# A change to a kernel

A Trainium2 kernel in raw Bass. Each change is traced through the code before it is run; then its result is given, and at the end why.

## The inputs

From the reference program:

~~~python
kernel_name = 'mk_perceiver_d1_seqx_r4_9545d5'
~~~

The reference program's inputs, by name, type and shape:

~~~text
x: float32 [2, 256, 256]
ctx_512: float32 [2, 4096, 128]
L0_xattn_Wq: float32 [256, 256]
L0_xattn_bq: float32 [256]
L0_xattn_Wk: float32 [128, 256]
L0_xattn_bk: float32 [256]
L0_xattn_Wv: float32 [128, 256]
L0_xattn_bv: float32 [256]
L0_xattn_Wo: float32 [256, 256]
L0_xattn_bo: float32 [256]
L0_attn_Wqkv_w: float32 [768, 256]
L0_attn_Wqkv_b: float32 [768]
L0_attn_proj: float32 [24, 16]
L0_attn_out_w: float32 [256, 256]
L0_attn_out_b: float32 [256]
L0_ffn_qw: float32 [256, 256]
L0_ffn_qb: float32 [256]
L0_ffn_kw: float32 [256, 64]
L0_ffn_kb: float32 [64]
L0_ffn_vw: float32 [256, 64]
L0_ffn_vb: float32 [64]
L0_ffn_ow: float32 [256, 256]
L0_ffn_ob: float32 [256]
L0_ffn_gate_w: float32 [256, 8]
L0_ffn_w1: float32 [8, 256, 512]
L0_ffn_w2: float32 [8, 512, 256]
L0_ffn_norm1_w: float32 [256]
L0_ffn_norm2_w: float32 [256]
~~~

## The kernel

This version passes the check below. Parts that the changes do not touch are left out, as marked.

~~~python
from contextlib import ExitStack
import concourse.bass as bass
from concourse import mybir
F32 = mybir.dt.float32
BF16 = mybir.dt.bfloat16
F16 = mybir.dt.float16
ALU = mybir.AluOpType
ACT = mybir.ActivationFunctionType
AX = mybir.AxisListType
P = 128
B, L, D = 2, 256, 256
H, DH = 16, 16
NK, DC = 4096, 128
RT = B * L // P
KT = D // P
GH = 4
NG = B * H // GH
M = 24
E, FF, CAP = 8, 512, 160
TPB = NK // P
VW = DH + 1
SCALE = 0.25
QSLOT = "hmhmlh"
KSLOT = "hhmmhl"
# ... lines 25 to 53 stand in the diff
        if s == SPG * g - 3:
            out.append(("QT", g))
        if s == SPG * (g + 1) + 4:
            out.append(("OT", g))
# ... lines 58 to 64 stand in the diff
def build(nc, t_in, out, stop=None):
    with ExitStack() as ctx:
        def sb(name, shape, dt=F32):
            return ctx.enter_context(nc.sbuf_tensor(name, shape, dt))
        def sem(name):
            return ctx.enter_context(nc.semaphore(name))
        ps = ctx.enter_context(nc.psum_tensor("ps", [P, 8, 512], F32))
        identf = sb("identf", [P, P])
        identb = sb("identb", [P, P], BF16)
        onesf = sb("onesf", [P, P])
        X = sb("X", [P, RT, D])
        lnx = sb("lnx", [P, RT, D])
        lnT = sb("lnT", [P, KT, B * L])
# ... lines 78 to 82 left out
        wq = sb("wq", [P, KT, D])
        wo = sb("wo", [P, KT, D])
        wk = sb("wk", [P, D])
        wv = sb("wv", [P, D])
        bqr = sb("bqr", [1, D])
        bor = sb("bor", [1, D])
        bkc = sb("bkc", [P, 2])
        bvb = sb("bvb", [P, D])
        big = sb("big", [P, 2, GH, NK], BF16)
        stack = big
        ctxn = stack[:, 1, :, :].rearrange("p j n -> p (j n)").bitcast(F32).rearrange(
            "p (b t c) -> p b t c", b=B, c=DC)
        ctxT = sb("ctxT", [P, B, NK])
        kpt = sb("kpt", [P, 3, NK], BF16)
        kh, km, kl = kpt[:, 0, :], kpt[:, 1, :], kpt[:, 2, :]
        kparts = {"h": kh, "m": km, "l": kl}
        kr = sb("kr", [P, 2, 512])
        Vg = sb("Vg", [P, 2, TPB * GH * VW + 32 - VW])
        PT = sb("PT", [P, 3, GH * L])
        qf = lnx
        qpt = sb("qpt", [P, 3, RT, D], BF16)
        qh, qm, ql = qpt[:, 0], qpt[:, 1], qpt[:, 2]
        qparts = {"h": qh, "m": qm, "l": ql}
        Qg = sb("Qg", [P, 2, 2 * GH, P], BF16)
        QS = sb("QS", [P, 2, 2 * GH * P], BF16)
        QT = sb("QT", [P, 2, 2 * GH * P], BF16)
        mx = sb("mx", [P, 2, 2 * GH, 8])
        nm = sb("nm", [P, 2 * GH])
        nr = sb("nr", [P, 2 * GH])
        OTs = sb("OTs", [P, L])
        rec = sb("rec", [P, 2, GH])
        att = sb("att", [P, RT, D])
        ST = [ps[:, 0:2, :], ps[:, 2:4, :]]
# ... lines 116 to 126 stand in the diff
        s_var = sem("s_var")
        s_std = sem("s_std")
        s_ln = sem("s_ln")
        s_lnT = sem("s_lnT")
        s_lnTc = sem("s_lnTc")
        s_q = sem("s_q")
# ... lines 133 to 139 stand in the diff
        s_sm = sem("s_sm")
        s_red = sem("s_red")
        s_st = sem("s_st")
        s_exp = sem("s_exp")
        s_pv = sem("s_pv")
        s_acc = sem("s_acc")
        s_aux = sem("s_aux")
        s_auxd = sem("s_auxd")
        s_khd = sem("s_khd")
        s_kl = sem("s_kl")
        s_qg = sem("s_qg")
# ... lines 151 to 153 left out
        def link_dve(ins):
            count["dve"] += 1
            ins.then_inc(s_dve, 1)
            nc.vector.wait_ge(s_dve, count["dve"])
        def link_act(ins):
            count["act"] += 1
            ins.then_inc(s_act, 1)
            nc.scalar.wait_ge(s_act, count["act"])
        def link_pool(ins):
            count["pool"] += 1
            ins.then_inc(s_pool, 1)
            nc.gpsimd.wait_ge(s_pool, count["pool"])
        xin = t_in["x"].rearrange("b (r p) d -> p (b r) d", p=P)
        cin = t_in["ctx_512"].rearrange("b (p t) c -> p b t c", p=P)
# ... lines 168 to 185 left out
        QN = view(bigw, 0, [P, RT, H, P], BF16)
        KN = view(bigw, 4096, [P, RT, H, P], BF16)
        FQ = view(bigw, 8192, [P, RT, H, P], BF16)
        FK = view(bigw, 12288, [P, RT, H, P], BF16)
# ... lines 190 to 196 left out
        PG = view(kw_, 0, [P, 2, GH * L])
        As = view(kw_, 2048, [P, RT, H, VW])
        Gs = view(kw_, 3136, [P, RT, H, VW])
        xT = view(vgw, 0, [P, 2, KT, B * L])
        xsq = view(vgw, 2048, [P, 2, KT, B * L])
        KSg = view(vgw, 0, [P, 2, 2 * GH * P], BF16)
        FQT = view(vgw, 1024, [P, 2, 2 * GH * P], BF16)
        FKT = view(vgw, 2048, [P, 2, 2 * GH * P], BF16)
        FKLT = view(vgw, 3072, [P, 2, 2 * GH * P], BF16)
# ... lines 206 to 208 left out
        krw = kr.rearrange("p a n -> p (a n)")
        wraw = view(bigw, 0, [P, 8, D])
        woT2 = view(ptw, 2048, [P, KT, D])
        projb = view(ptw, 1024, [P, 2, 8 * M])
        OTg = view(ptw, 2560, [P, L])
        wn1 = view(ptw, 1024, [P, D])
        wn2 = view(ptw, 1280, [P, D])
        gate = view(ptw, 1536, [P, KT, E])
        lowb = view(ptw, 1600, [P, 2, P], BF16)
        maskq = view(krw, 0, [P, 2, L], F16)
        maskk = view(krw, 256, [P, 2, L], F16)
        wmask = view(krw, 512, [P, 2, L])
# ... lines 221 to 237 stand in the diff
                link_pool(pool.memset(identf[:, :], 0.0))
                link_pool(pool.affine_select(out=identf[:, :], in_=identf[:, :], compare_op=ALU.not_equal, fill=1.0,
# ... lines 240 to 252 stand in the diff
                act.dma_start(bor[:, :], t_in["L0_xattn_bo"].rearrange("(a n) -> a n", a=1)).then_inc(s_w1, 16)
                act.wait_ge(s_var, 1)
                act.activation(sd[:, :], ve[:, :], ACT.Sqrt).then_inc(s_std, 1)
# ... lines 256 to 271 stand in the diff
                    link_dve(dve.bn_stats(bst[:, R, :], X[:, R, :]))
                    link_dve(dve.bn_aggr(mv[:, R, :], bst[:, R, :]))
                dve.tensor_scalar(ve[:, :], mv[:, :, 1], 1e-5, None, ALU.add).then_inc(s_var, 1)
                dve.wait_ge(s_std, 1)
                link_dve(dve.reciprocal(rs[:, :], sd[:, :]))
# ... lines 277 to 292 stand in the diff
                pe.wait_ge(s_ln, RT)
                for k in range(KT):
# ... lines 295 to 347 stand in the diff
                            c = i % 8
                            pool.wait_ge(s_auxd, AUX_NO[kind, i] + 1)
                            sl = slice(512 * c, 512 * c + 512)
                            if i >= 8:
                                for par in range(2):
                                    pool.wait_ge(s_stack[par][c // 4], SPI * (i // 8))
# ... lines 354 to 379 stand in the diff
                    if 0 <= s < SEND:
                        act.wait_ge(s_st, s + 1)
                        if s >= 3:
                            act.wait_ge(s_pv, s - 2)
                        act.activation(PT[:, s % 3, :], ST[s % 2], ACT.Exp, scale=SCALE).then_inc(s_exp, 1)
                    if s > SPG and s % SPG == 1:
                        g = s // SPG - 1
                        act.wait_ge(s_pv, SPG * (g + 1))
                        if g >= 1:
                            act.wait_ge(s_auxd, AUX_NO["OT", g - 1] + 1)
                        act.activation(OTs[:, :], ACC[:, 0:L], ACT.Copy).then_inc(s_acc, 1)
                    for kind, i in aux_of(s):
                        if kind == "C":
                            act.wait_ge(s_aux, AUX_NO[kind, i] + 1)
                            act.activation(ctxT[:, 1, 512 * i:512 * i + 512], AUXB, ACT.Copy).then_inc(s_auxd, 1)
                        if kind == "K":
                            half, c = (i // 8) % 2, i % 8
                            act.wait_ge(s_aux, AUX_NO[kind, i] + 1)
                            if i >= 8:
                                for par in range(2):
                                    act.wait_ge(s_stack[par][c // 4], SPI * (i // 8))
                                    act.wait_ge(s_stackp[par][c // 4], PLI * (i // 8))
                            act.activation(kh[:, 512 * c:512 * c + 512], AUXB, ACT.Identity,
                                           bias=bkc[:, half:half + 1]).then_inc(s_khd, 1)
                        if kind == "V":
                            hf, v = divmod(i, 8)
                            act.wait_ge(s_aux, AUX_NO[kind, i] + 1)
                            for gg in range(2):
                                if hf >= 1:
                                    act.wait_ge(s_pv, SPG * (2 * hf - 2 + gg) + 4 * v + 4)
                                o = Vg[:, gg, 4 * v * GH * VW:(4 * v + 4) * GH * VW].rearrange(
                                    "p (t j d) -> p t j d", t=4, d=VW)
                                src = AUXB.rearrange("p (t g j d) -> p t g j d", t=4, g=2, d=DH)
                                ins = act.activation(o[:, :, :, 0:DH], src[:, :, gg], ACT.Copy)
                            ins.then_inc(s_auxd, 1)
# ... lines 415 to 427 stand in the diff
                            q = Qg[:, g % 2, :, :]
                            link_dve(dve.tensor_reduce(nm[:, :], mx[:, g % 2, :, :], AX.X, ALU.max, negate=True))
                            link_dve(dve.tensor_copy(q[:, :, SROWS], nm[:, :]))
                            link_dve(dve.tensor_tensor(nr[:, :], nm[:, :], q[:, :, SROWS], ALU.subtract))
                            link_dve(dve.tensor_copy(q[:, :, SROWS + 1], nr[:, :]))
                            dve.tensor_tensor(q[:, :, SROWS + 2], nr[:, :], q[:, :, SROWS + 1],
                                              ALU.subtract).then_inc(s_mp, 1)
# ... lines 435 to 441 stand in the diff
                            dve.scalar_tensor_tensor(out=kr[:, i % 2, :], in0=AUXB, scalar=bkc[:, half:half + 1],
                                                     in1=kh[:, 512 * c:512 * c + 512], op0=ALU.add,
                                                     op1=ALU.subtract).then_inc(s_auxd, 1)
                        if kind in ("QS", "QT"):
                            dve.wait_ge(s_aux, a + 1)
                            dve.tensor_copy((QS if kind == "QS" else QT)[:, i % 2, :],
                                            AUXB.bitcast(BF16)).then_inc(s_auxd, 1)
                        if kind == "OT":
                            b, hg = divmod(i, 4)
                            dve.wait_ge(s_aux, a + 1)
                            o = AUXB[:, 0:2 * P].rearrange("p (q j d) -> p q j d", q=2, d=32)
                            link_dve(dve.reciprocal(rec[:, :, :], o[:, :, :, DH]))
                            dst = att[:, 2 * b:2 * b + 2, 64 * hg:64 * hg + 64].rearrange("p q (j d) -> p q j d", d=DH)
                            for q in range(2):
                                ins = dve.tensor_tensor(dst[:, q], o[:, q, :, 0:DH],
                                                        rec[:, q, :].unsqueeze(2).broadcast_to([P, GH, DH]), ALU.mult)
# ... lines 458 to 464 stand in the diff
                        if s >= 2:
# ... lines 466 to 471 stand in the diff
                                           QT[0:MROWS, g % 2, L * j:L * j + L], start=True, stop=True)
                        mm.then_inc(s_st, 1)
                    if 2 <= s < SEND + 2:
                        g, t = divmod(s - 2, SPG)
                        pe.wait_ge(s_exp, s - 1)
                        if t == 0 and g >= 1:
                            pe.wait_ge(s_acc, g)
                        if t % 4 == 0:
                            pe.wait_ge(s_auxd, AUX_NO["V", 8 * (g // 2) + t // 4] + 1)
                        for j in range(GH):
                            v0 = (GH * t + j) * VW
                            mm = pe.matmul(ACC[32 * j:32 * j + 32, 0:L], Vg[:, g % 2, v0:v0 + 32],
                                           PT[:, (s - 2) % 3, L * j:L * j + L], start=(t == 0), stop=(t == SPG - 1))
                        mm.then_inc(s_pv, 1)
                    for n in units_of(s):
                        g, u = divmod(n, UPG)
# ... lines 488 to 500 stand in the diff
                        a = AUX_NO[kind, i]
                        if a:
                            pe.wait_ge(s_auxd, a)
                        if kind == "C":
                            if i % 2 == 0:
                                pe.wait_ge(s_ctx[4 + i // 2], 16)
                            for q in range(4):
                                mm = pe.transpose(AUXB[:, P * q:P * q + P], ctxn[:, 1, 4 * i + q, :], identf[:, :])
                        if kind == "K":
                            b, half = divmod(i // 8, 2)
                            c = i % 8
                            mm = pe.matmul(AUXB, wk[:, P * half:P * half + P], ctxT[:, b, 512 * c:512 * c + 512],
                                           start=True, stop=True)
                        if kind == "V":
                            b, half = divmod(i // 8, 2)
                            for q in range(4):
                                t = 4 * (i % 8) + q
                                mm = pe.matmul(AUXB[:, P * q:P * q + P], ctxT[:, b, P * t:P * t + P],
                                               wv[:, P * half:P * half + P], start=True, stop=True)
                        if kind in ("QS", "QT"):
                            pe.wait_ge(s_qg if kind == "QS" else s_mp, i + 1)
                            for r in range(2 * GH):
                                mm = pe.transpose(AUXB.bitcast(BF16)[:, P * r:P * r + P], Qg[:, i % 2, r, :],
                                                  identb[:, :])
                        if kind == "OT":
                            pe.wait_ge(s_acc, i + 1)
                            for q in range(2):
                                mm = pe.transpose(AUXB[:, P * q:P * q + P], OTs[:, P * q:P * q + P], identf[:, :])
                        mm.then_inc(s_aux, 1)
        def store_x(src):
            with nc.Block() as block:
                @block.sync
                def _(sp):
                    sp.dma_start(out.rearrange("b (r p) d -> p (b r) d", p=P), src).then_inc(s_out, 16)
                    sp.wait_ge(s_out, 16)
                    if stop in ("x1", "x2"):
                        sp.wait_ge(s_wl3, 128 if stop == "x2" else 112)
                        sp.wait_ge(s_wl4, 128)
# ... lines 539 to 585 left out
        def ln_dve(dve, n, eps):
# ... lines 587 to 589 left out
            dve.tensor_scalar(ve[:, :], mv[:, :, 1], eps, None, ALU.add).then_inc(s_var, 1)
            dve.wait_ge(s_std, n + 1)
            link_dve(dve.reciprocal(rs[:, :], sd[:, :]))
            for R in range(RT):
                dve.tensor_scalar(lnx[:, R, :], X[:, R, :], mv[:, R, 0:1], rs[:, R:R + 1],
                                  ALU.subtract, ALU.mult).then_inc(s_ln, 1)
# ... lines 596 to 603 left out
        def rows_T_act(act, n):
            for k in range(KT):
                act.wait_ge(s_lnT, KT * n + k + 1)
                act.activation(lnT[:, k, :], LB[k], ACT.Copy).then_inc(s_lnTc, 1)
        def project_pe(pe, n, w, brow):
            for R in range(RT):
# ... lines 610 to 612 left out
                pe.matmul(o, onesf[0:1, :], brow, start=False, stop=True).then_inc(s_op, 1)
# ... lines 614 to 619 left out
        with nc.Block() as block:
            @block.sync
            def _(sp):
                sp.dma_start(wraw[:, 0:6, :], t_in["L0_attn_Wqkv_w"].rearrange("(w p) k -> p w k", p=P)).then_inc(s_wl, 16)
                sp.dma_start(wraw[:, 6:8, :], t_in["L0_attn_out_w"].rearrange("(w p) k -> p w k", p=P)).then_inc(s_wl, 16)
                sp.dma_start(bqkv, t_in["L0_attn_Wqkv_b"].rearrange("(a n) -> a n", a=1)).then_inc(s_wl, 16)
                sp.dma_start(b_out2, t_in["L0_attn_out_b"].rearrange("(a n) -> a n", a=1)).then_inc(s_wl, 16)
                sp.dma_start(b_q3, t_in["L0_ffn_qb"].rearrange("(a n) -> a n", a=1)).then_inc(s_wl3, 16)
                sp.dma_start(b_o3, t_in["L0_ffn_ob"].rearrange("(a n) -> a n", a=1)).then_inc(s_wl3, 16)
                sp.dma_start(bkv[:, 0:64], t_in["L0_ffn_kb"].rearrange("(a n) -> a n", a=1)).then_inc(s_wl3, 16)
                sp.dma_start(bkv[:, 64:128], t_in["L0_ffn_vb"].rearrange("(a n) -> a n", a=1)).then_inc(s_wl3, 16)
                sp.dma_start(wq[:, :, :], t_in["L0_ffn_qw"].rearrange("(k p) n -> p k n", p=P)).then_inc(s_wl3, 16)
                kvw = t_in["L0_ffn_kw"].rearrange("(k p) n -> p k n", p=P)
                sp.dma_start(wk.rearrange("p (k n) -> p k n", k=4)[:, 0:2, :], kvw).then_inc(s_wl3, 16)
                sp.dma_start(wk.rearrange("p (k n) -> p k n", k=4)[:, 2:4, :],
                             t_in["L0_ffn_vw"].rearrange("(k p) n -> p k n", p=P)).then_inc(s_wl3, 16)
                for e in range(E):
                    sp.dma_start(w1[:, e, :, :], t_in["L0_ffn_w1"][e].rearrange("(k p) f -> p k f", p=P)).then_inc(s_wl4, 16)
                sp.wait_ge(s_cst2, 1)
                for j in range(8):
                    sp.dma_start(projb[DH * j:DH * j + DH, 0, M * j:M * j + M],
                                 t_in["L0_attn_proj"].rearrange("m d -> d m"),
                                 allow_slow_non_contiguous=True).then_inc(s_wp, 16)
            @block.gpsimd
            def _(pool):
# ... lines 645 to 668 left out
                pool.tensor_copy(identh[:, :], identf[:, :]).then_inc(s_cst2, 1)
                pool.wait_ge(s_wT, 8)
                pool.memset(QN[:, :, :, SROWS:P], 0.0).then_inc(s_b, 1)
                pool.memset(KN[:, :, :, SROWS:P], 1.0).then_inc(s_b, 1)
# ... lines 673 to 699 left out
            def _(act):
                rows_T_act(act, 1)
                for w in range(8):
                    act.wait_ge(s_wT, w + 1)
                    o = wqkvT[:, :, P * w:P * w + P] if w < 6 else woT2[:, :, P * (w - 6):P * (w - 6) + P]
                    act.activation(o, WB[w % 2][:, 0:2 * P].rearrange("p (k n) -> p k n", k=KT), ACT.Copy).then_inc(s_wTc, 1)
                ln_act(act, 1)
                rows_T_act(act, 2)
                for R in range(RT):
                    act.wait_ge(s_qkv, 2 * R + 1)
                    act.activation(QK[:, R, :], ps[:, 2 * (R % 2), :], ACT.Copy).then_inc(s_qkvc, 1)
# ... lines 711 to 713 left out
                    act.activation(V2[:, R, 0:H * VW].rearrange("p (h d) -> p h d", d=VW)[:, :, 0:DH],
                                   ps[:, 2 * (R % 2) + 1, 0:D].rearrange("p (h d) -> p h d", d=DH),
                                   ACT.Copy).then_inc(s_qkvc, 1)
                act.wait_ge(s_qkvc, 2 * RT)
                for side, T in enumerate((QN, KN)):
                    act.activation(T[:, :, :, 0:DH], QK[:, :, D * side:D * side + D].rearrange(
                        "p r (h d) -> p r h d", d=DH), ACT.Copy).then_inc(s_ph, 1)
                for n in range(4):
                    side, k = divmod(n, KT)
                    act.wait_ge(s_xt, n + 1)
                    act.activation(xsq[:, side, k, :], ps[:, 4 + n, :], ACT.Square).then_inc(s_sq, 1)
                for side, f in enumerate((fq, fk)):
                    act.wait_ge(s_fs, side + 1)
                    act.activation(f[:, :, :, :], f[:, :, :, :], ACT.Exp).then_inc(s_fe, 1)
            @block.vector
            def _(dve):
                dve.wait_ge(s_w1, 128)
                for R in range(RT):
                    ins = dve.tensor_tensor(att[:, R, :], att[:, R, :], bvb[:, :], ALU.add)
                ins.then_inc(s_attb, 1)
                residual_dve(dve, 0)
                ln_dve(dve, 1, 1e-5)
                dve.wait_ge(s_cst2, 3)
                sc = acc[:, 0:2, :]
                link_dve(dve.tensor_scalar(sc, maskk[:, :, :], 0.0, 0.25, ALU.is_equal, ALU.mult))
                link_dve(dve.tensor_tensor(wmask[:, :, :], wmask[:, :, :], sc, ALU.subtract))
                for n in range(4):
                    side, k = divmod(n, KT)
                    dve.wait_ge(s_sq, n + 1)
                    dve.tensor_scalar(xT[:, side, k, :], ps[:, 4 + n, :], 0.5, None, ALU.mult).then_inc(s_xtc, 1)
                for side, f in enumerate((fq, fk)):
                    for R in range(RT):
                        pf = ps[:, R, 0:H * M].rearrange("p (h m) -> p h m", m=M)
                        dve.wait_ge(s_f, RT * side + R + 1)
                        if side == 0:
                            link_dve(dve.tensor_reduce(qls[:, R, :], pf, AX.X, ALU.max))
                            ins = dve.tensor_tensor(f[:, R, :, :], pf,
                                                    qls[:, R, :].unsqueeze(2).broadcast_to([P, H, M]), ALU.subtract)
                            ins.then_inc(s_fr, 1)
                        else:
                            dve.tensor_reduce(mkx[:, H * R:H * R + H], pf, AX.X, ALU.max).then_inc(s_mk, 1)
# ... lines 755 to 758 left out
                dve.tensor_reduce(mkc, ps[0:64, 4, 0:P], AX.X, ALU.max).then_inc(s_mkc, 1)
                dve.wait_ge(s_mkT, 2)
                dve.tensor_reduce(mkr.rearrange("p (b h) -> p b h", b=B),
                                  ps[0:1, 5, 0:64].rearrange("p (b q h) -> p b h q", b=B, q=2),
                                  AX.X, ALU.max).then_inc(s_mkc, 1)
                dve.wait_ge(s_mkT, 3)
                link_dve(dve.tensor_copy(kls, ps[:, 6, 0:32].rearrange("p (b h) -> p b h", b=B)))
                for R in range(RT):
                    pf = ps[:, R, 0:H * M].rearrange("p (h m) -> p h m", m=M)
                    ins = dve.tensor_tensor(fk[:, R, :, :], pf,
# ... lines 769 to 771 left out
                for side, (T, sm_, sl_) in enumerate(((QN, 1, 4), (KN, 2, 5))):
                    dve.wait_ge(s_ph, side + 1)
                    q = QK[:, :, D * side:D * side + D].rearrange("p r (h d) -> p r h d", d=DH)
                    for R in range(RT):
                        link_dve(dve.tensor_tensor(q[:, R], q[:, R], T[:, R, :, 0:DH], ALU.subtract))
                        link_dve(dve.tensor_copy(T[:, R, :, DH * sm_:DH * sm_ + DH], q[:, R]))
                        ins = dve.tensor_tensor(T[:, R, :, DH * sl_:DH * sl_ + DH], q[:, R],
# ... lines 779 to 781 left out
                    ins.then_inc(s_p, 1)
                dve.wait_ge(s_qkv, 2 * RT)
                dve.wait_ge(s_b, 5)
                for side, (f, T, h_, m_, l_) in enumerate(((fq, FQ, 0, 1, None), (fk, FK, 0, 2, None))):
                    dve.wait_ge(s_fe, side + 1)
                    link_dve(dve.tensor_scalar(f[:, :, :, :], f[:, :, :, :], 1e-4, None, ALU.add))
                    for R in range(RT):
# ... lines 789 to 792 left out
                        ins = dve.tensor_tensor(lo, f[:, R], T[:, R, :, M * m_:M * m_ + M], ALU.subtract)
                        if R < RT - 1:
                            link_dve(ins)
                    ins.then_inc(s_p, 1)
            @block.tensor
            def _(pe):
                pe.wait_ge(s_attb, 1)
                rows_T_pe(pe, 1, att)
                pe.wait_ge(s_lnTc, 2 * KT)
# ... lines 802 to 811 left out
                pe.wait_ge(s_lnTc, 3 * KT)
                pe.wait_ge(s_wp, 16 * 8)
                pe.wait_ge(s_wTc, 8)
                for R in range(RT):
                    if R >= 2:
                        pe.wait_ge(s_qkvc, 2 * R - 2)
                    for part, (lo, hi) in enumerate(((0, 2 * D), (2 * D, 3 * D))):
# ... lines 819 to 821 left out
                        pe.matmul(o, onesf[0:1, :], bqkv[:, lo:hi], start=False, stop=True).then_inc(s_qkv, 1)
# ... lines 823 to 843 left out
                pe.transpose(ps[0:64, 4, 0:P], mkx, identf[:, :]).then_inc(s_mkT, 1)
                pe.wait_ge(s_mkc, 1)
                pe.transpose(ps[0:1, 5, 0:64], mkc, identf[0:64, 0:64]).then_inc(s_mkT, 1)
                pe.wait_ge(s_mkc, 2)
                pe.matmul(ps[:, 6, 0:32], onesf[0:1, :], mkr, start=True, stop=True).then_inc(s_mkT, 1)
# ... lines 849 to 853 left out
        def attention(masked):
# ... lines 855 to 873 left out
            src = {"Q": QN, "K": KN, "FQ": FQ, "FK": FK}
# ... lines 875 to 884 left out
            with nc.Block() as block:
                if masked:
                    @block.sync
                    def _(sp):
                        sp.dma_start(wo[:, :, :], t_in["L0_ffn_ow"].rearrange("(k p) n -> p k n", p=P)).then_inc(s_wl3, 16)
# ... lines 890 to 896 left out
                def _(pe):
                    def rows_T(kind, g):
# ... lines 899 to 901 left out
                        b, hg = divmod(g, 4)
# ... lines 903 to 905 left out
                        for j in range(NKJ if kind == "K" else GH):
                            for q in range(2):
# ... lines 908 to 913 left out
                                else:
                                    T = QN if kind == "QT" else src[kind]
# ... lines 916 to 922 left out
                    for i in range(NG + 1):
                        if i < NG:
# ... lines 925 to 930 left out
                            for q in range(2):
                                o = sg_bank(("S", i, q))
                                if q == 0:
                                    pe.wait_ge(*read(use_no["Q", i]))
                                    pe.wait_ge(*read(use_no["K", i]))
# ... lines 936 to 948 left out
                        if i >= 1:
                            g = i - 1
                            b, hg = divmod(g, 4)
                            rows_T("QT", g)
                            pe.wait_ge(*read(use_no["QT", g]))
# ... lines 954 to 1008 left out
                def copy_T(eng, who, kind, g):
                    n = use_no[kind, g]
                    eng.wait_ge(ts["a_t"], b0["a_t"] + n + 1)
# ... lines 1012 to 1014 left out
                    if who == "act":
                        eng.activation(o, i_, ACT.Copy).then_inc(ts["a_td_act"], 1)
                    else:
                        eng.tensor_copy(o, i_).then_inc(ts["a_td_dve"], 1)
                @block.scalar
                def _(act):
                    for i in range(NG + 1):
# ... lines 1022 to 1028 left out
                        if i >= 1:
# ... lines 1030 to 1040 left out
                            act.activation(OTs[:, :], ps[:, 6, 0:L], ACT.Copy).then_inc(ts["a_acc"], 1)
                            if masked:
                                if g >= 1:
                                    act.wait_ge(*read(use_no["OG", g - 1]))
                                act.activation(OTg[:, :], ps[:, 7, 0:L], ACT.Copy).then_inc(ts["a_acc"], 1)
                @block.vector
                def _(dve):
                    for i in range(NG + 1):
                        if i < NG:
                            b, hg = divmod(i, 4)
# ... lines 1051 to 1055 left out
                            for q in range(2):
                                n = sg_no["S", i, q]
                                dve.wait_ge(ts["a_s"], b0["a_s"] + n + 1)
                                dve.tensor_reduce(nmall[:, 2 * b + q, 4 * hg:4 * hg + 4],
                                                  ps[:, 2:4, :].rearrange("p a (j n) -> p (a j) n", n=L),
                                                  AX.X, ALU.max, negate=True).then_inc(ts["a_sr"], 1)
# ... lines 1062 to 1067 left out
                            dve.tensor_tensor(q_[:, :, :, SROWS + 2], nrs, q_[:, :, :, SROWS + 1],
                                              ALU.subtract).then_inc(ts["a_mp"], 1)
                        if i >= 1:
                            g = i - 1
                            b, hg = divmod(g, 4)
# ... lines 1073 to 1085 left out
                            for kind, S_ in (("O", As), ("OG", Gs)) if masked else (("O", As),):
# ... lines 1087 to 1089 left out
                                for q in range(2):
                                    ins = dve.tensor_copy(S_[:, 2 * b + q, 4 * hg:4 * hg + 4, :], o[:, q, :, 0:VW])
# ... lines 1092 to 1107 left out
        with nc.Block() as block:
            @block.vector
            def _(dve):
                link_dve(dve.tensor_scalar(t1, Y, 1e-24, None, ALU.max))
                for R in range(RT):
                    ins = dve.tensor_tensor(t2[:, R, :], qls[:, R, :], kls[:, R // 2, :], ALU.add)
# ... lines 1114 to 1128 left out
                for R in range(RT):
# ... lines 1130 to 1134 left out
                    ins = dve.tensor_tensor(a_, a_, g_, ALU.add)
# ... lines 1136 to 1239 left out
        with nc.Block() as block:
# ... lines 1241 to 1257 left out
            def _(dve):
# ... lines 1259 to 1293 left out
                for e in range(E):
                    for R in range(RT):
                        if R % 2 == 0:
                            dve.wait_ge(s7["m_y"], 2 * e + R // 2 + 1)
                        ins = dve.scalar_tensor_tensor(out=acc[:, R, :], in0=ps[:, 4 + 2 * (e % 2) + R // 2, 256 * (R % 2):256 * (R % 2) + 256],
# ... lines 1299 to 1389 left out
~~~

## The check

Each version is built for the chip and then run in the instruction-level simulator with its race detector on. The run must end, and the outputs must be finite and agree with the reference within bounds. A version can fail by a data race, a semaphore race, a deadlock, NaN or inf, wrong values, a read of memory that it has not written, or a refusal by the build. The simulator fills memory that was never written with NaN and refuses most reads of bytes that still belong to an earlier tile.

## Change 1, to the kernel above

~~~diff
--- before.py
+++ after.py
@@ -25,29 +25,25 @@
 NS = len(QSLOT)
 SROWS = NS * DH
 MROWS = SROWS + 3
-SPS = 4
+SPS = 5
 SPI, PLI = 16 * GH * SPS, 16 * GH * (NS - SPS)
 LEAD = 5
 SPG = TPB
 UPG = 64
-S0 = -(SPG + LEAD) - 8
+S0 = -(SPG + LEAD) - 1
 SEND = NG * SPG
 def aux_of(s):
     out = []
-    if s < 0:
-        if 0 <= s - S0 < 8:
-            out.append(("K", s - S0))
-        if 8 <= s - S0 < 16:
-            out.append(("C", s - S0 - 8))
-        if s - S0 >= 17 and (s - S0 - 17) % 3 == 0 and (s - S0 - 17) // 3 < 8:
-            out.append(("V", (s - S0 - 17) // 3))
-    elif s < 64 * 3 + 34 + 8:
-        v, r = divmod(s - 38, 4)
-        if r == 0 and v >= 0 and v % 16 < 8 and v // 16 < 3:
-            out.append(("V", 8 * (v // 16 + 1) + v % 16))
-        c, r = divmod(s - 4, 4)
-        if r == 0 and c >= 0 and c % 16 < 8 and c // 16 < 3:
-            out.append(("K", 8 * (c // 16 + 1) + c % 16))
+    if 1 <= s - S0 < 9:
+        out.append(("C", s - S0 - 1))
+    if s - S0 >= 10 and (s - S0 - 10) % 3 == 0 and (s - S0 - 10) // 3 < 8:
+        out.append(("V", (s - S0 - 10) // 3))
+    for e in range(1, 4):
+        for c in range(8):
+            if s == 2 * SPG * (e - 1) - 8 + 4 * c:
+                out.append(("K", 8 * e + c))
+            if s == 2 * SPG * (e - 1) + 38 + 4 * c:
+                out.append(("V", 8 * e + c))
     for g in range(NG):
         if s == SPG * (g - 1) - LEAD - (1 if g == 0 else 2):
             out.append(("QS", g))
@@ -58,7 +54,7 @@
     return out
 AUX = [(s, kind, i) for s in range(S0, SEND + 8) for kind, i in aux_of(s)]
 AUX_NO = {(kind, i): n for n, (s, kind, i) in enumerate(AUX)}
-assert len(AUX_NO) == 32 + 32 + 8 + 3 * NG
+assert len(AUX_NO) == 24 + 32 + 8 + 3 * NG
 def units_of(s):
     first = UPG + 2 * (s + LEAD)
     return range(max(first, 0), max(min(first + 2, UPG * NG), 0))
@@ -116,11 +112,20 @@
         SM = [ps[:, 4, :], ps[:, 5, :]]
         ACC = ps[:, 6, :]
         AUXB = ps[:, 7, :]
+        def max_bank(n):
+            return [SM[0], SM[1], ps[:, 0, :], ps[:, 1, :], ps[:, 2, :], ps[:, 3, :]][n % 6 if n < UPG else n % 2]
         s_x = sem("s_x")
         s_w1 = sem("s_w1")
         s_ctx = [sem(f"s_ctx{i}") for i in range(8)]
         s_const = sem("s_const")
         s_vg1 = sem("s_vg1")
+        s_ones1 = sem("s_ones1")
+        s_wk = sem("s_wk")
+        s_wq = sem("s_wq")
+        s_k = sem("s_k")
+        s_kh = sem("s_kh")
+        s_km = sem("s_km")
+        s_kr = sem("s_kr")
         s_pool = sem("s_pool")
         s_dve = sem("s_dve")
         s_act = sem("s_act")
@@ -133,7 +138,7 @@
         s_qf = sem("s_qf")
         s_qp = sem("s_qp")
         s_ct = sem("s_ct")
-        s_ctc = [sem("s_ctc_act"), sem("s_ctc_dve")]
+        s_ctc = sem("s_ctc")
         s_stack = [[sem(f"s_stack{p}{h}") for h in range(2)] for p in range(2)]
         s_stackp = [[sem(f"s_stackp{p}{h}") for h in range(2)] for p in range(2)]
         s_ones = sem("s_ones")
@@ -221,17 +226,56 @@
         small = Qg.rearrange("p a r n -> p (a r n)").bitcast(F32)
         identh = sb("identh", [P, P], F16)
         rows = sb("rows", [1, 6 * D + 128])
-        CB = [ps[:, i, :] for i in range(4)]
-        NCT = TPB // 4
+        def load_slots(eng, g, half, slots, signal):
+            if g == 0 and signal is s_stack[0][half]:
+                eng.wait_ge(s_km, 4 * half + 4)
+            else:
+                eng.wait_ge(s_kl, 8 * (g // 2) + 4 * half + 4)
+            if g >= 2:
+                eng.wait_ge(s_st, SPG * (g - 2) + 16 * (half + 1))
+            elif g == 1 and half == 0:
+                eng.wait_ge(s_auxd, AUX_NO["C", 7] + 1)
+            for j in range(GH):
+                r = 64 * (g % 2) + DH * j
+                for n in slots:
+                    eng.dma_start(stack[DH * n:DH * n + DH, g % 2, j, 2048 * half:2048 * half + 2048],
+                                  kparts[KSLOT[n]][r:r + DH, 2048 * half:2048 * half + 2048]).then_inc(signal, 16)
+        def load_slots_sp(sp, g, half):
+            load_slots(sp, g, half, range(SPS), s_stack[g % 2][half])
+        def load_slots_pool(pool, g, half):
+            load_slots(pool, g, half, range(SPS, NS), s_stackp[g % 2][half])
+        def group_rows(pool, g):
+            b, hg = divmod(g, 4)
+            pool.wait_ge(s_qp, b + 1)
+            if g >= 2:
+                pool.wait_ge(s_auxd, AUX_NO["QT", g - 2] + 1)
+            for n in range(NS):
+                o = Qg[:, g % 2, :, DH * n:DH * n + DH].rearrange("p (j q) d -> p q j d", q=2)
+                src = qparts[QSLOT[n]][:, 2 * b:2 * b + 2, 64 * hg:64 * hg + 64].rearrange(
+                    "p q (j d) -> p q j d", d=DH)
+                for q in range(2):
+                    ins = pool.tensor_copy(o[:, q], src[:, q])
+            ins.then_inc(s_qg, 1)
+        CB = [ps[:, i, :] for i in range(2)]
+        KB = [ps[:, 2 + i, :] for i in range(2)]
         LB = [ps[:, 4 + i, :] for i in range(2)]
         QB = [ps[:, 6 + i, 0:256] for i in range(2)]
+        NCT = TPB // 4
         with nc.Block() as block:
             @block.sync
             def _(sp):
+                def chunk(i):
+                    b, q = divmod(i, 4)
+                    sp.dma_start(ctxn[:, b, 8 * q:8 * q + 8, :], cin[:, b, 8 * q:8 * q + 8, :]).then_inc(s_ctx[i], 16)
                 sp.dma_start(X[:, :, :], xin).then_inc(s_x, 16)
                 for i in range(8):
-                    b, q = divmod(i, 4)
-                    sp.dma_start(ctxn[:, b, 8 * q:8 * q + 8, :], cin[:, b, 8 * q:8 * q + 8, :]).then_inc(s_ctx[i], 16)
+                    chunk(i)
+                sp.wait_ge(s_vg1, 1)
+                ones = stack[SROWS:MROWS, 0, 0, 0:512]
+                sp.dma_start(stack[SROWS:MROWS, 0, :, :].rearrange("p j (c n) -> p (j c) n", n=512)[:, 1:32, :],
+                             ones.unsqueeze(1).broadcast_to([3, 31, 512])).then_inc(s_ones, 16)
+                load_slots_sp(sp, 0, 0)
+                load_slots_sp(sp, 0, 1)
             @block.gpsimd
             def _(pool):
                 pool.memset(onesf[:, :], 1.0).then_inc(s_const, 1)
@@ -240,13 +284,21 @@
                                              base=0, pattern=[[-1, P]], channel_multiplier=1))
                 pool.tensor_copy(identb[:, :], identf[:, :]).then_inc(s_const, 1)
                 pool.memset(Qg[:, :, :, :], 0.0).then_inc(s_const, 1)
+                for c in range(NCT):
+                    pool.wait_ge(s_km, c + 1)
+                    sl = slice(512 * c, 512 * c + 512)
+                    pool.tensor_tensor(kl[:, sl], kr[:, c % 2, :], km[:, sl], ALU.subtract).then_inc(s_kl, 1)
+                load_slots_pool(pool, 0, 0)
+                pool.wait_ge(s_const, 3)
+                group_rows(pool, 0)
+                load_slots_pool(pool, 0, 1)
             @block.scalar
             def _(act):
-                act.dma_start(wq[:, :, :], t_in["L0_xattn_Wq"].rearrange("(k p) n -> p k n", p=P)).then_inc(s_w1, 16)
-                act.dma_start(bqr[:, :], t_in["L0_xattn_bq"].rearrange("(a n) -> a n", a=1)).then_inc(s_w1, 16)
-                act.dma_start(wk[:, :], t_in["L0_xattn_Wk"]).then_inc(s_w1, 16)
+                act.dma_start(wk[:, :], t_in["L0_xattn_Wk"]).then_inc(s_wk, 16)
                 act.dma_start(bkc[:, :], t_in["L0_xattn_bk"].rearrange("(k p) -> p k", p=P),
-                              allow_slow_non_contiguous=True).then_inc(s_w1, 16)
+                              allow_slow_non_contiguous=True).then_inc(s_wk, 16)
+                act.dma_start(wq[:, :, :], t_in["L0_xattn_Wq"].rearrange("(k p) n -> p k n", p=P)).then_inc(s_wq, 16)
+                act.dma_start(bqr[:, :], t_in["L0_xattn_bq"].rearrange("(a n) -> a n", a=1)).then_inc(s_wq, 16)
                 act.dma_start(wv[:, :], t_in["L0_xattn_Wv"]).then_inc(s_w1, 16)
                 act.dma_start(bvb[:, :], t_in["L0_xattn_bv"].partition_broadcast(P)).then_inc(s_w1, 16)
                 act.dma_start(wo[:, :, :], t_in["L0_xattn_Wo"].rearrange("(k p) n -> p k n", p=P)).then_inc(s_w1, 16)
@@ -256,16 +308,21 @@
                 for k in range(KT):
                     act.wait_ge(s_lnT, k + 1)
                     act.activation(lnT[:, k, :], LB[k], ACT.Copy).then_inc(s_lnTc, 1)
-                for R in range(RT):
-                    act.wait_ge(s_q, R + 1)
-                    act.activation(qf[:, R, :], QB[R % 2], ACT.Copy).then_inc(s_qf, 1)
-                for n in range(0, NCT, 2):
-                    act.wait_ge(s_ct, n + 1)
-                    b, c = 0, n
-                    act.activation(ctxT[:, b, 512 * c:512 * c + 512], CB[n % 4], ACT.Copy).then_inc(s_ctc[0], 1)
+                act.wait_ge(s_wk, 32)
+                for c in range(NCT + 1):
+                    if c < NCT:
+                        act.wait_ge(s_k, c + 1)
+                        act.activation(kh[:, 512 * c:512 * c + 512], KB[c % 2], ACT.Identity,
+                                       bias=bkc[:, 0:1]).then_inc(s_kh, 1)
+                    if c >= 1:
+                        act.wait_ge(s_kr, c)
+                        act.activation(km[:, 512 * c - 512:512 * c], kr[:, (c - 1) % 2, :], ACT.Copy).then_inc(s_km, 1)
+                    if 4 <= c < 4 + RT:
+                        act.wait_ge(s_q, c - 3)
+                        act.activation(qf[:, c - 4, :], QB[c % 2], ACT.Copy).then_inc(s_qf, 1)
             @block.vector
             def _(dve):
-                dve.memset(stack[SROWS:MROWS, 0, :, :], 1.0).then_inc(s_ones, 1)
+                dve.memset(stack[SROWS:MROWS, 0, 0, 0:512], 1.0).then_inc(s_vg1, 1)
                 dve.memset(Vg[:, :, :], 1.0).then_inc(s_vg1, 1)
                 dve.wait_ge(s_x, 16)
                 for R in range(RT):
@@ -277,16 +334,24 @@
                 for R in range(RT):
                     dve.tensor_scalar(lnx[:, R, :], X[:, R, :], mv[:, R, 0:1], rs[:, R:R + 1],
                                       ALU.subtract, ALU.mult).then_inc(s_ln, 1)
-                for R in range(RT):
-                    dve.wait_ge(s_qf, R + 1)
-                    link_dve(dve.tensor_copy(qh[:, R, :], qf[:, R, :]))
-                    link_dve(dve.tensor_tensor(qf[:, R, :], qf[:, R, :], qh[:, R, :], ALU.subtract))
-                    link_dve(dve.tensor_copy(qm[:, R, :], qf[:, R, :]))
-                    dve.tensor_tensor(ql[:, R, :], qf[:, R, :], qm[:, R, :], ALU.subtract).then_inc(s_qp, 1)
-                for n in range(1, NCT, 2):
-                    dve.wait_ge(s_ct, n + 1)
-                    b, c = 0, n
-                    dve.tensor_copy(ctxT[:, b, 512 * c:512 * c + 512], CB[n % 4]).then_inc(s_ctc[1], 1)
+                for c in range(NCT + 1):
+                    if c < NCT:
+                        dve.wait_ge(s_ct, c + 1)
+                        dve.tensor_copy(ctxT[:, 0, 512 * c:512 * c + 512], CB[c % 2]).then_inc(s_ctc, 1)
+                    if c >= 1:
+                        dve.wait_ge(s_kh, c)
+                        if c >= 3:
+                            dve.wait_ge(s_kl, c - 2)
+                        dve.scalar_tensor_tensor(out=kr[:, (c - 1) % 2, :], in0=KB[(c - 1) % 2], scalar=bkc[:, 0:1],
+                                                 in1=kh[:, 512 * c - 512:512 * c], op0=ALU.add,
+                                                 op1=ALU.subtract).then_inc(s_kr, 1)
+                dve.wait_ge(s_qf, RT)
+                for r in range(0, RT, 2):
+                    t = slice(r, r + 2)
+                    link_dve(dve.tensor_copy(qh[:, t, :], qf[:, t, :]))
+                    link_dve(dve.tensor_tensor(qf[:, t, :], qf[:, t, :], qh[:, t, :], ALU.subtract))
+                    link_dve(dve.tensor_copy(qm[:, t, :], qf[:, t, :]))
+                    dve.tensor_tensor(ql[:, t, :], qf[:, t, :], qm[:, t, :], ALU.subtract).then_inc(s_qp, 1)
             @block.tensor
             def _(pe):
                 pe.wait_ge(s_const, 2)
@@ -295,53 +360,42 @@
                     for R in range(RT):
                         mm = pe.transpose(LB[k][:, P * R:P * R + P], lnx[:, R, P * k:P * k + P], identf[:, :])
                     mm.then_inc(s_lnT, 1)
-                pe.wait_ge(s_w1, 128)
-                pe.wait_ge(s_lnTc, KT)
-                for R in range(RT):
-                    if R >= 2:
-                        pe.wait_ge(s_qf, R - 1)
-                    for k in range(KT):
-                        pe.matmul(QB[R % 2], lnT[:, k, P * R:P * R + P], wq[:, k, :], start=(k == 0), stop=False)
-                    pe.matmul(QB[R % 2], onesf[0:1, :], bqr[:, :], start=False, stop=True).then_inc(s_q, 1)
-                for n in range(NCT):
-                    if n % 2 == 0:
-                        pe.wait_ge(s_ctx[n // 2], 16)
-                    if n >= 4:
-                        pe.wait_ge(s_ctc[n % 2], (n - 4) // 2 + 1)
-                    b, c = 0, n
-                    for i in range(4):
-                        mm = pe.transpose(CB[n % 4][:, P * i:P * i + P], ctxn[:, b, 4 * c + i, :], identf[:, :])
-                    mm.then_inc(s_ct, 1)
+                pe.wait_ge(s_wk, 32)
+                for c in range(NCT + 1):
+                    if c < NCT:
+                        if c % 2 == 0:
+                            pe.wait_ge(s_ctx[c // 2], 16)
+                        if c >= 2:
+                            pe.wait_ge(s_ctc, c - 1)
+                        for i in range(4):
+                            mm = pe.transpose(CB[c % 2][:, P * i:P * i + P], ctxn[:, 0, 4 * c + i, :], identf[:, :])
+                        mm.then_inc(s_ct, 1)
+                    if c >= 1:
+                        pe.wait_ge(s_ctc, c)
+                        if c >= 3:
+                            pe.wait_ge(s_kr, c - 2)
+                        pe.matmul(KB[(c - 1) % 2], wk[:, 0:P], ctxT[:, 0, 512 * c - 512:512 * c],
+                                  start=True, stop=True).then_inc(s_k, 1)
+                    if 3 <= c < 3 + RT:
+                        R = c - 3
+                        if R == 0:
+                            pe.wait_ge(s_wq, 32)
+                            pe.wait_ge(s_lnTc, KT)
+                        if R >= 2:
+                            pe.wait_ge(s_qf, R - 1)
+                        for k in range(KT):
+                            pe.matmul(QB[R % 2], lnT[:, k, P * R:P * R + P], wq[:, k, :], start=(k == 0), stop=False)
+                        pe.matmul(QB[R % 2], onesf[0:1, :], bqr[:, :], start=False, stop=True).then_inc(s_q, 1)
         with nc.Block() as block:
             @block.sync
             def _(sp):
-                for g in range(NG):
+                sp.wait_ge(s_auxd, AUX_NO["C", 7] + 1)
+                sp.dma_start(stack[SROWS:MROWS, 1, :, :], stack[SROWS:MROWS, 0, :, :]).then_inc(s_ones1, 16)
+                for g in range(1, NG):
                     for half in range(2):
-                        sp.wait_ge(s_kl, 8 * (g // 2) + 4 * half + 4)
-                        if g >= 2:
-                            sp.wait_ge(s_st, SPG * (g - 2) + 16 * (half + 1))
-                        elif g == 1 and half == 0:
-                            sp.wait_ge(s_auxd, AUX_NO["C", 7] + 1)
-                        for j in range(GH):
-                            r = 64 * (g % 2) + DH * j
-                            for n in range(SPS):
-                                sp.dma_start(stack[DH * n:DH * n + DH, g % 2, j, 2048 * half:2048 * half + 2048],
-                                             kparts[KSLOT[n]][r:r + DH, 2048 * half:2048 * half + 2048])\
-                                  .then_inc(s_stack[g % 2][half], 16)
+                        load_slots_sp(sp, g, half)
             @block.gpsimd
             def _(pool):
-                def slots_low(g, half):
-                    pool.wait_ge(s_kl, 8 * (g // 2) + 4 * half + 4)
-                    if g >= 2:
-                        pool.wait_ge(s_st, SPG * (g - 2) + 16 * (half + 1))
-                    elif g == 1 and half == 0:
-                        pool.wait_ge(s_auxd, AUX_NO["C", 7] + 1)
-                    for j in range(GH):
-                        r = 64 * (g % 2) + DH * j
-                        for n in range(SPS, NS):
-                            pool.dma_start(stack[DH * n:DH * n + DH, g % 2, j, 2048 * half:2048 * half + 2048],
-                                           kparts[KSLOT[n]][r:r + DH, 2048 * half:2048 * half + 2048])\
-                                .then_inc(s_stackp[g % 2][half], 16)
                 for s in range(S0, SEND):
                     for kind, i in aux_of(s):
                         if kind == "K":
@@ -354,26 +408,17 @@
                                     pool.wait_ge(s_stackp[par][c // 4], PLI * (i // 8))
                             link_pool(pool.tensor_copy(km[:, sl], kr[:, i % 2, :]))
                             pool.tensor_tensor(kl[:, sl], kr[:, i % 2, :], km[:, sl], ALU.subtract).then_inc(s_kl, 1)
-                    for g in range(NG):
-                        if s == max(SPG * (g - 1) - LEAD - 6, S0):
-                            b, hg = divmod(g, 4)
-                            if g >= 2:
-                                pool.wait_ge(s_auxd, AUX_NO["QT", g - 2] + 1)
-                            for n in range(NS):
-                                o = Qg[:, g % 2, :, DH * n:DH * n + DH].rearrange("p (j q) d -> p q j d", q=2)
-                                src = qparts[QSLOT[n]][:, 2 * b:2 * b + 2, 64 * hg:64 * hg + 64].rearrange(
-                                    "p q (j d) -> p q j d", d=DH)
-                                for q in range(2):
-                                    ins = pool.tensor_copy(o[:, q], src[:, q])
-                            ins.then_inc(s_qg, 1)
-                    if s - S0 == 3:
-                        slots_low(0, 0)
-                    if s - S0 == 7:
-                        slots_low(0, 1)
-                        slots_low(1, 0)
-                        slots_low(1, 1)
-                    if 0 < s < SPG * (NG - 2) + 1 and s % 16 == 0:
-                        slots_low(s // 32 + 2 - (s % 32 == 0), 0 if s % 32 else 1)
+                    for g in range(1, NG):
+                        if s == SPG * (g - 1) - LEAD - 25:
+                            group_rows(pool, g)
+                    g, r = divmod(s + 2 * SPG, SPG)
+                    if s == -28:
+                        load_slots_pool(pool, 1, 0)
+                        load_slots_pool(pool, 1, 1)
+                    if s >= 0 and r == 16 and g < NG:
+                        load_slots_pool(pool, g, 0)
+                    if s > 0 and r == 0 and g - 1 < NG:
+                        load_slots_pool(pool, g - 1, 1)
             @block.scalar
             def _(act):
                 for s in range(S0, SEND + 8):
@@ -415,13 +460,10 @@
             @block.vector
             def _(dve):
                 for s in range(S0, SEND + 8):
-                    if s == S0 + 17:
-                        dve.wait_ge(s_auxd, AUX_NO["C", 7] + 1)
-                        dve.memset(stack[SROWS:MROWS, 1, :, :], 1.0).then_inc(s_ones, 1)
                     for n in units_of(s):
                         g, u = divmod(n, UPG)
                         dve.wait_ge(s_sm, n + 1)
-                        dve.tensor_reduce(mx[:, g % 2, u % 8, u // 8:u // 8 + 1], SM[n % 2], AX.X,
+                        dve.tensor_reduce(mx[:, g % 2, u % 8, u // 8:u // 8 + 1], max_bank(n), AX.X,
                                           ALU.max).then_inc(s_red, 1)
                         if u == UPG - 1:
                             dve.wait_ge(s_red, n + 1)
@@ -435,7 +477,7 @@
                     for kind, i in aux_of(s):
                         a = AUX_NO[kind, i]
                         if kind == "K":
-                            dve.wait_ge(s_khd, i + 1)
+                            dve.wait_ge(s_khd, i - 7)
                             if i >= 2:
                                 dve.wait_ge(s_kl, i - 1)
                             half, c = (i // 8) % 2, i % 8
@@ -458,7 +500,7 @@
                             ins.then_inc(s_auxd, 1)
             @block.tensor
             def _(pe):
-                pe.wait_ge(s_ones, 1)
+                pe.wait_ge(s_ones, 16)
                 for s in range(S0, SEND + 8):
                     if 0 <= s < SEND:
                         g, t = divmod(s, SPG)
@@ -466,6 +508,8 @@
                             pe.wait_ge(s_exp, s - 1)
                         if t == 0:
                             pe.wait_ge(s_auxd, AUX_NO["QT", g] + 1)
+                        if s == SPG:
+                            pe.wait_ge(s_ones1, 16)
                         for j in range(GH):
                             mm = pe.matmul(ST[s % 2][:, j // 2, 256 * (j % 2):256 * (j % 2) + 256],
                                            stack[0:MROWS, g % 2, j, P * t:P * t + P],
@@ -488,13 +532,13 @@
                         c, r = divmod(u, 8)
                         if u == 0:
                             pe.wait_ge(s_auxd, AUX_NO["QS", g] + 1)
-                            pe.wait_ge(s_ones, min(g + 1, 2))
                         if u % 32 == 0:
                             pe.wait_ge(s_stack[g % 2][u // 32], SPI * (g // 2 + 1))
                             pe.wait_ge(s_stackp[g % 2][u // 32], PLI * (g // 2 + 1))
-                        if n >= 2:
-                            pe.wait_ge(s_red, n - 1)
-                        pe.matmul(SM[n % 2], QS[0:SROWS, g % 2, P * r:P * r + P],
+                        m = 6 if n < UPG else 2
+                        if n >= m:
+                            pe.wait_ge(s_red, n - m + 1)
+                        pe.matmul(max_bank(n), QS[0:SROWS, g % 2, P * r:P * r + P],
                                   stack[0:SROWS, g % 2, r // 2, 512 * c:512 * c + 512],
                                   start=True, stop=True).then_inc(s_sm, 1)
                     for kind, i in aux_of(s):
~~~

### Trace

1. The hunks in order, without judgement.
 - Constants and `aux_of`: `SPS` 4→5, `S0` now -38; K auxiliaries 0..7 are gone, the later K are re-timed, C and V keep their steps, and the assert becomes 24+32+8+24.
 - `max_bank` lets group 0's maxima use PSUM banks 4, 5, 0..3. New semaphores: `s_ones1, s_wk, s_wq, s_k, s_kh, s_km, s_kr`. `s_ctc` becomes a single semaphore.
 - First block: helpers `load_slots`, `group_rows`; CB = banks 0-1, KB = 2-3. SP replicates the ones rows and loads group 0. Pool makes `kl`, fills Qg group 0 and loads slot 5.
 - Scalar: four weight DMAs move from `s_w1` to `s_wk`/`s_wq`; kh/km/qf loop. Vector: ctxT/kr loop, then qh/qm/ql by pairs. PE: merged C/K/Q loop, with the `s_w1` wait removed.
 - Second block: SP copies the ones to stack 1; Pool is re-timed; DVE uses `max_bank` and `s_khd >= i - 7`; PE's `s_ones`/`s_ones1` and unit waits change.

2. Schedule numbers. SPG=32, NG=8, SEND=256. QS0 is at -38 (index 0), C0..7 at -37..-30 (1..8), V0..7 at -28..-7, K8..15 at -8..20, QT0 at -3. K16.. start at 56, K24.. at 120. OT7 is at 260, below 264. The total is 112, as the assert says. Where V7 and QS1 share s=-7, every engine follows the same list order.

3. First-block PE loop: can it stall or overwrite a bank? At c=0, CB[0] is filled and `s_ct`=1. At c=1, CB[1] is filled, `s_ctc>=1` is awaited, KB[0] is written and `s_k`=1. At c=3, `s_ctc>=2` protects CB[1], and `s_kr>=1` protects KB[0] after both of its readers, since DVE's kr waited `s_kh>=1`. At c=5, `s_k`=5 is raised before R=2 waits `s_qf>=1`. ACT at c=4 needs `s_k>=5`, `s_kr>=4` and `s_q>=1`, all reachable. At c=8 only chunk 7's matmul remains. No cycle.

4. kr slots: DVE at c=3 rewrites kr[0] after `s_kl >= 1`, and Pool reached that kl after `s_km >= 1`, so both readers are finished. In the second block `s_kl` continues from 8. K8 rewrites kr[0] after `s_kl>=7`, and `s_khd` starts at 1 for i=8, matching `i - 7`.

5. Does slot loading see finished parts? KSLOT `hhmmhl` with five SP slots gives h,h,m,m,h, so `s_km >= 4*half+4` is enough for group 0. Slot 5 is l and waits `s_kl`. The counts are 16·4·5=320=SPI and 64=PLI. Pool at s=16 loads (2,0), needing `s_kl>=12`; K8..11 were handled at -8..4. At s=32 it needs 16, with K15 at 20. The last pair is s=176 and s=192 for group 7. This closes.

6. Ones rows: the memset covers 512 columns, `s_vg1>=1` gates SP, and 31 copies of 512 fill the remaining 15872 of 16384. Could the later copy to stack 1 read rows whose DMA is unfinished, as SP has no `s_ones` wait? It waits `s_auxd` up to C7, and PE passed `pe.wait_ge(s_ones, 16)` before any C transpose, so the order is transitive. Group 1's PV-side use is gated by `s_ones1`.

7. `max_bank`: n=6 waits `s_red>=1` and n=63 waits 58, so the same bank's reduce is over. n=64 falls to bank 4 with `s_red>=63`, covering n=60. ST's banks 0-3 at s=0 follow QT0, which follows `s_mp`, which follows all group 0 reduces.

8. Qg: `group_rows(pool, 0)` follows `s_const>=3`, the memset. qpt is gated by `s_qp >= b+1`, and DVE now increments it twice, once per pair of rows. Groups from 2 on wait for QT g-2. This is consistent.

9. Now the weights. Before, eight DMAs raised `s_w1` to 128 and PE held `pe.wait_ge(s_w1, 128)`, which was removed. It covered wq, bqr, wk, bkc, wv, bvb, wo, bor. The replacements are `pe.wait_ge(s_wk, 32)` for wk/bkc and `pe.wait_ge(s_wq, 32)` for wq/bqr. Who now waits for wv? The DMA is `act.dma_start(wv[:, :], ...).then_inc(s_w1, 16)`. The reader is PE's V branch: `mm = pe.matmul(AUXB[:, P * q:P * q + P], ctxT[...], wv[:, P * half:P * half + P], ...)`, first at s=-28.

10. Does some chain close it? Before V0, PE waits `s_auxd >= 9`, which comes from QS0 and C0..7, none waiting `s_w1`. ACT's first-block body waits `s_wk`, `s_k`, `s_kr`, `s_q`, not `s_w1`. Could the wk or wq waits stand in, as the same queue issued those first? They are earlier DMAs, and the Trainium skill's DMA page says that completion is not FIFO per issuing engine and that the dependent reader must have the full completion count. The block boundary is a step between engines; no printed line there waits for `s_w1`. So the DMA write of wv and PE's read are unordered. In time the transfer probably lands long before, so the values would be right, but the detector judges ordering.

11. A second consequence: `s_w1` now collects only wv, bvb, wo, bor, 4·16=64. The untouched block after the attention still has `dve.wait_ge(s_w1, 128)`. No printed line adds to `s_w1` beyond the four; some lines are left out, but PE's old wait of 128 matched exactly the eight. DVE would then stop there, `s_attb` would never rise, and PE's `pe.wait_ge(s_attb, 1)` would hang with it.

12. Remaining places: bkc for DVE's kr is reached through `s_kh` after ACT's `s_wk` wait. lnx is reused as qf only after `s_lnTc>=KT` and `s_q`. The new AP operands keep their engines legal: Pool touches only SBUF, and DVE's kr has one PSUM tensor plus SBUF kh.

13. Forecast. Two faults come from the same renaming. The unordered wv read is met first, at s=-28 in the second block, on every schedule, as no wait on `s_w1` precedes it. The wait for 128 with only 64 available lies a whole attention later. The expected first failure is a data race on wv; if the detector let it go, a hang would follow at the `s_w1` wait.

Verdict before the run: it fails with a data race (chance of passing: 3 in 100).

### Result

The version failed with a data race.

~~~text
RaceCondition: Single-core race (core 0)
READ(wv) without proper synchronization with prior op WRITE(wv) that updates s_w1 to 16, but this READ only waited on s_w1 >= 0. The prior op is SDMA packets on HWDGE queue of Activation (qActDynamicHW) engines 0,1,2,3,4,5,6,7,8,9,10,11,12,13,14,15 (#4 on engine 0).
Prior Instruction I-162 : ACT DMACopy out=[dt.float32@wv_set:[[256, 128], [1, 256]]] in=[dt.float32@in_L0_xattn_Wv_dram_set:[[256, 128], [1, 256]]] queue=qActDynamicHW mode=Copy oob_is_err=True cce_op=AluOpType.bypass single_packet=False ant_dge_precooked=True  update:S[s_w1]+=16
Current Instruction I-3528 :  PE Matmult wait:S[s_auxd]>=9 out=[dt.float32@ps_set+3584:[[4096, 128], [1, 128]]] in=[dt.float32@wv_set:[[256, 128], [1, 128]], dt.float32@ctxT_set:[[8192, 128], [1, 128]]] start_tensor_calc=True stop_tensor_calc=True tile_size=(128, 128) tile_position=(0, 0) 
~~~

## Trying a fix

Steps 9 and 10 found it: prior I-162 is the wv DMA raising `s_w1` to 16; current I-3528 is the V transfer's PE matmul, holding only `s_auxd>=9`, hence `s_w1 >= 0`. A full wait for 64 is needed, and step 11's stale 128 must follow.

~~~diff
--- before.py
+++ after.py
@@ -502,4 +502,5 @@
             def _(pe):
                 pe.wait_ge(s_ones, 16)
+                pe.wait_ge(s_w1, 64)
                 for s in range(S0, SEND + 8):
                     if 0 <= s < SEND:
@@ -772,5 +773,5 @@
             @block.vector
             def _(dve):
-                dve.wait_ge(s_w1, 128)
+                dve.wait_ge(s_w1, 64)
                 for R in range(RT):
                     ins = dve.tensor_tensor(att[:, R, :], att[:, R, :], bvb[:, :], ALU.add)
~~~

The four remaining DMAs supply exactly 64 and need nothing from PE, so the new wait cannot deadlock. It orders wv before every V matmul, and wo and bor before any later PE reader; DVE's lowered wait still covers bvb. The risk is a left-out line that still counts `s_w1`, `s_ones` or `s_vg1` the old way, or a second race in the reordered loads. The printed counts agree, so a pass is likelier. Chance of passing: 84 in 100.

The patched version passed the check.

The pass confirms both edits together: the race report is gone, and the run ends with `s_w1` waited at 64. Neither hunk was tested alone, no hang was seen, and nothing was run on a chip. The patch is a cure that keeps the change's split loads. PE's second block, QS0 and the C transposes included, now waits for all four loads, though V0 is the first printed reader of wv. While the four share `s_w1`, no smaller count shows that wv has landed, so V0 itself needs the full 64; only the place of the wait is earlier than needed.

## Why change 1 failed

The rule is from the Trainium skill's DMA page: a read of DMA data must be ordered after that DMA's full completion count; issue order on a queue is no substitute. The wait may stand on the reader's engine or on another engine in a chain of waits that leads to the reader, as the wait on `s_wk` does for DVE's read of bkc. Before the change PE's `pe.wait_ge(s_w1, 128)` in the first block protected the V matmuls.

The second rule is that a wait's count has to be reachable.

A chip has the same unordered read. Whether stale bytes would appear was not tested. The DVE wait for 128 would stop a chip too, by the printed arithmetic.

The trace in hindsight. The forecast was right, by the right cause. Steps 9 and 10 decided it.

Step 6 holds one false clause: "Group 1's PV-side use is gated by `s_ones1`". The wait at `s == SPG` stands before the score matmul that reads `stack[0:MROWS, ...]`; the PV matmul reads Vg and PT. The step's conclusion is unaffected.

Step 2 gives a wrong total: 24+32+8+24 is 88, not 112, and the assert, with `3 * NG` = 24, says 88. Nothing in the forecast rests on that number.

Step 11's count of 64 agrees with the patched version, which waits for 64 in both places and ends. The hang itself was not run. Step 11 leaned partly on left-out lines and said so.

To carry over. When DMAs are moved from one shared semaphore to several and the old wait is removed, list every tensor that the old count covered and find, for each reader, a full-count wait on the semaphore that its DMA now raises, either on the reader's engine or in a chain of waits that leads to it. Include the tensors that stay on the old semaphore, as wv did; then recount every remaining wait on the old one.
